# A change to a kernel

A Trainium2 kernel in raw Bass. Each change is traced through the code before it is run; then its result is given, and at the end why.

## The inputs

From the reference program:

~~~python
kernel_name = 'mk_audio_tower_d1_tok_audfeat512_r4_9cf363'
~~~

The reference program's inputs, by name, type and shape:

~~~text
x: float32 [64, 750, 2]
L0_tok_W: float32 [256, 128]
L0_tok_b: float32 [128]
L0_tok_gamma: float32 [128]
L0_tok_beta: float32 [128]
L0_attn_in_proj_w: float32 [384, 128]
L0_attn_in_proj_b: float32 [384]
L0_attn_out_proj_w: float32 [128, 128]
L0_attn_out_proj_b: float32 [128]
L0_attn_t: float32 [8]
L0_ffn_router_w: float32 [16, 128]
L0_ffn_gate_w: float32 [16, 128, 256]
L0_ffn_up_w: float32 [16, 128, 256]
L0_ffn_down_w: float32 [16, 256, 128]
~~~

## The kernel

This version passes the check below. Parts that the changes do not touch are left out, as marked.

~~~python
from contextlib import ExitStack
import numpy as np
import concourse.bass as bass
from concourse import mybir
F32 = mybir.dt.float32
U32 = mybir.dt.uint32
I32 = mybir.dt.int32
ALU = mybir.AluOpType
ACT = mybir.ActivationFunctionType
AX_X = mybir.AxisListType.X
P = 128
B = 64
S = 10
T = S // 2
D = 128
H = 8
DH = D // H
E = 16
F = 256
TOPK = 2
TOK = B * S
CHUNKS = S + 1
WROW = 2 * F + F
MAXB = TOK // P
NOV = (TOK * TOPK - E) // P
# ... lines 26 to 33 stand in the diff
FAR = -1e30
C_ID = 0
C_TRI = C_ID + P
C_ONE = C_TRI + P
C_HEAD = C_ONE + P
C_IOTA = C_HEAD + (2 * S - 1) * H
C_EBASE = C_IOTA + E
C_PAR = C_EBASE + TOPK * E
C_DIST = C_PAR + P
C_HALF = C_DIST + T * S
C_THR = C_HALF + T
C_BLK = C_THR + MAXB - 1
C_DST = C_BLK + NOV
C_TOK = C_DST + TOPK * T
C_WQKV = C_TOK + T
C_WOUT = C_WQKV + 3 * D
# ... lines 50 to 52 left out
C_END = C_BQKV + 3
def constants():
    p = np.arange(P)
    c = np.zeros((P, C_WQKV), np.float32)
    c[:, C_ID:C_ID + P] = np.eye(P)
    c[:, C_TRI:C_TRI + P] = p[:, None] < p[None, :]
# ... lines 59 to 65 stand in the diff
    c[:, C_HALF:C_HALF + T] = -0.5
    c[:, C_THR:C_THR + MAXB - 1] = P * np.arange(1, MAXB)
    c[:, C_BLK:C_BLK + NOV] = np.arange(NOV)
# ... lines 69 to 72 left out
def audio_tower(nc, first, rows_d, gb, t_head, table, toks, expert_w, out):
    with ExitStack() as ctx:
        def sb(name, shape, dt=F32):
            return ctx.enter_context(nc.sbuf_tensor(name, shape, dt))
        def sem(name):
            return ctx.enter_context(nc.semaphore(name))
        ps = ctx.enter_context(nc.psum_tensor("ps", [P, 8, 512], F32))
# ... lines 80 to 87 left out
        cst = sb("cst", [P, C_END])
        expW = sb("expW", [P, E * WROW])
# ... lines 90 to 99 left out
        hb = sb("hb", [P, T, D])
# ... lines 101 to 111 left out
        prod = sb("prod", [P, T, S * P])
        sT = sb("sT", [S * H, T, P])
        mx = sb("mx", [P, 2, H])
        den = sb("den", [P, 2, H])
        rden = sb("rden", [P, 2, H])
# ... lines 117 to 123 stand in the diff
        oh = sb("oh", [P, T, TOPK, E])
        count0 = sb("count0", [1, E])
        chosen = sb("chosen", [1, E])
# ... lines 127 to 129 left out
        spick = sb("spick", [P, T, TOPK, TOPK, E])
        slot = sb("slot", [P, T, TOPK], U32)
        ovm = sb("ovm", [1, E, MAXB - 1])
        nov = sb("nov", [1, E])
        novi = sb("novi", [1, E])
        eom = sb("eom", [1, NOV, E])
        eov = sb("eov", [1, NOV, E])
        eof = sb("eof", [1, NOV])
        eof2 = sb("eof2", [1, NOV])
        eob = sb("eob", [1, NOV])
        eor = sb("eor", [1, NOV])
# ... lines 141 to 161 stand in the diff
        in_ln = sem("in_ln")
        in_head = sem("in_head")
        in_table = sem("in_table")
        in_expert = sem("in_expert")
# ... lines 166 to 168 left out
        s_blank = sem("s_blank")
# ... lines 170 to 195 left out
        oT_ready = sem("oT_ready")
        a_ps = sem("a_ps")
# ... lines 198 to 204 stand in the diff
        wrc_ps = sem("wrc_ps")
        wrc_ready = sem("wrc_ready")
# ... lines 207 to 214 left out
        cnt_ps = sem("cnt_ps")
# ... lines 216 to 235 stand in the diff
        yt_ready = sem("yt_ready")
        comb_ps = sem("comb_ps")
        yb_in = [sem(f"yb_in{n}") for n in range(2)]
        fin_ready = sem("fin_ready")
        s_out = sem("s_out")
        ident = cst[:, C_ID:C_ID + P]
        outW = cst[:, C_WOUT:C_WOUT + D]
        routeW = cst[:, C_WROUTE:C_WROUTE + E]
        KEYS, VALUES, QUERIES = 0, 2, 6
# ... lines 245 to 256 stand in the diff
                query.rearrange("p (r b) -> p r b", r=2).unsqueeze(1).broadcast_to([P, b - a, 2, B]),
                kT[:, a * B:b * B].rearrange("p (k b) -> p k b", k=b - a).unsqueeze(2)
                .broadcast_to([P, b - a, 2, B]), ALU.mult)
# ... lines 260 to 271 left out
        def stream_ps(t):
# ... lines 273 to 281 stand in the diff
            sp.dma_start(xw[:, :], first).then_inc(in_first, 16)
            sp.dma_start(headT[:, :], t_head.partition_broadcast(2)).then_inc(in_head, 16)
            sp.wait_ge(s_blank, 2)
            sp.wait_ge(in_table, 16)
# ... lines 286 to 313 stand in the diff
            with sp.If(n_over > 1):
                with sp.Fori(1, NOV) as i:
# ... lines 316 to 331 stand in the diff
                nc.gpsimd.tensor_tensor(rstd[:, a:b], mve[:, a:b], cst[:, C_HALF + a:C_HALF + b],
# ... lines 333 to 337 left out
            nc.gpsimd.tensor_tensor(hb[:, :, :], h[:, :, :], gbo[:, 2, :].unsqueeze(1).broadcast_to([P, T, D]),
                                    ALU.add).then_inc(hb_ready, 1)
# ... lines 340 to 344 left out
            for t in range(T):
                pool.wait_ge(x2_ready, t + 1)
                nc.gpsimd.tensor_copy(pay[:, 1, t, 0:D], pay[:, 0, t, 0:D]).then_inc(twin_ready, 1)
                pool.wait_ge(w_ready, t + 1)
                pool.wait_ge(slot_ready, t + 1)
                for j in range(TOPK):
# ... lines 351 to 372 stand in the diff
            act.dma_start(tokB[0:1, :], rows_d).then_inc(in_rows, 16)
            act.dma_start(gbo[:, :, :].rearrange("p a d -> p (a d)"), gb.partition_broadcast(P)).then_inc(in_ln, 16)
            act.dma_start(cst[:, :], table).then_inc(in_table, 16)
# ... lines 376 to 381 left out
            nc.scalar.copy(wrc[:, :], ps[:, IDLE, 2 * P:2 * P + E]).then_inc(wrc_ready, 1)
            act.wait_ge(wor_ps, 1)
            nc.scalar.copy(wor[:, :], ps[:, IDLE, 3 * P:3 * P + E]).then_inc(wor_ready, 1)
            for t in range(0, T, 2):
                act.wait_ge(xnT_ps, t + 1)
                nc.scalar.copy(*twice(t)).then_inc(xnT_even, 1)
            act.wait_ge(qk_ps, 1)
            nc.scalar.activation(kT[:, :], ps[:, KEYS:KEYS + 2, :].rearrange("p a b -> p (a b)")[:, 0:TOK],
                                 ACT.Identity, bias=cst[:, C_BQKV + 1:C_BQKV + 2]).then_inc(k_ready, 1)
# ... lines 391 to 401 left out
            def take_heads(i):
                act.wait_ge(o_ps, i + 1)
                nc.scalar.activation(oT[:, i, :], ps[:, HEADS[i % 2], 0:P], ACT.Identity,
                                     bias=cst[:, C_BQKV + 2:C_BQKV + 3]).then_inc(oT_ready, 1)
            def take_residual():
                act.wait_ge(hbT_ps, 1)
                nc.scalar.copy(hbT[:, 0:4, :].rearrange("p t b -> p (t b)"), ps[:, HEADS[0], :])
                nc.scalar.copy(hbT[:, 4, :], ps[:, HEADS[1], 2 * P:3 * P]).then_inc(hbT_ready, 1)
            def normalised(t):
# ... lines 411 to 421 left out
                nc.scalar.activation(pay[:, 0, t, 0:D], stream_ps(t), ACT.Identity,
# ... lines 423 to 429 stand in the diff
                nc.scalar.activation(pay[:, 1, t, D + 1:D + 2], ed[:, t:t + 1], ACT.Copy,
                                     scale=pay[:, 0, t, D + 1:D + 2]).then_inc(w_ready, 1)
# ... lines 432 to 449 left out
            normalised(3)
# ... lines 451 to 491 stand in the diff
            def mark(ins):
                count[0] += 1
                ins.then_inc(dv, 1)
                return count[0]
            def need(step):
                dve.wait_ge(dv, step)
            nc.vector.memset(tokB[:, :], 0.0).then_inc(tokB_clear, 1)
# ... lines 499 to 505 stand in the diff
                    dve.wait_ge(proj_ps, t + 1)
                    got = mark(nc.vector.bn_stats(stats[:, t, :], ps[:, t, 0:D]))
# ... lines 508 to 514 left out
                nc.vector.tensor_scalar(mve[:, a:b], mv[:, a:b, 1], EPS_TOK, None, ALU.add).then_inc(var_ready, 1)
# ... lines 516 to 554 left out
            need(mark(nc.vector.tensor_tensor(
                bias[:, :, :].rearrange("r t (k h) -> r (t k) h", h=H),
# ... lines 557 to 563 stand in the diff
            def multiply(i, a, b):
                products(nc.vector, i, ps[:, QUERIES, i * P:(i + 1) * P], a, b).then_inc(prod_first, 1)
            def minus_max(i):
# ... lines 567 to 570 left out
                nc.vector.tensor_tensor(s, s, mx[:, b, :].unsqueeze(1).broadcast_to([P, S, H]),
                                        ALU.subtract).then_inc(sub_ready, 1)
# ... lines 573 to 589 left out
            def route(i):
# ... lines 591 to 595 left out
                nc.vector.tensor_tensor(
                    oh[:, i, :, :], cst[:, C_IOTA:C_IOTA + E].unsqueeze(1).broadcast_to([P, TOPK, E]),
                    topi[:, i, 0:TOPK].unsqueeze(2).broadcast_to([P, TOPK, E]), ALU.is_equal).then_inc(oh_ready, 1)
                nc.vector.tensor_tensor(gap[:, i:i + 1], top[:, i, 1:2], top[:, i, 0:1], ALU.subtract)
            def slots(t):
# ... lines 601 to 603 left out
                need(mark(nc.vector.tensor_tensor(
                    spick[:, t, :, :, :], oh[:, t, :, :].unsqueeze(2).broadcast_to([P, TOPK, TOPK, E]),
                    rank.unsqueeze(1).broadcast_to([P, TOPK, TOPK, E]), ALU.mult)))
# ... lines 607 to 612 stand in the diff
            minus_max(0)
# ... lines 614 to 625 left out
            weigh(3)
# ... lines 627 to 731 stand in the diff
            def keep_clock(n, bank=IDLE):
                for _ in range(n):
                    mm(ps[:, bank, 0:P], zeros[:, :], zeros[:, :], start=True, stop=True)
# ... lines 735 to 739 left out
            for t in range(T):
                mm(ps[:, t, 0:D], ones[:, :], tokB[:, 0:D], start=True, stop=False)
                for c in range(2):
                    a = (2 * t + c) * B
                    last = mm(ps[:, t, 0:D], xT[:, a:a + P], tokW[:, c, :], start=False, stop=(c == 1))
                last.then_inc(proj_ps, 1)
# ... lines 746 to 771 left out
            for k in range(S):
                last = values(k)
            last.then_inc(v_ps, 1)
            def scores(i, first=0, end=S):
# ... lines 776 to 786 left out
                for k in range(first, end):
# ... lines 788 to 790 left out
                    last = mm(o, cst[:, w:w + S * H], prod[:, i, k * P:(k + 1) * P], start=False, stop=(k == S - 1))
                if end == S:
                    last.then_inc(sT_ps, 1)
            def scores_T(i):
                pe.wait_ge(sT_ready, i + 1)
                nc.tensor.transpose(ps[:, SCORES[i], 0:S * H], sT[:, i, :],
                                    cst[0:S * H, C_ID:C_ID + S * H]).then_inc(scores_ps, 1)
            def residual_T():
                pe.wait_ge(q_ready, 1)
                pe.wait_ge(hb_ready, 1)
# ... lines 801 to 812 stand in the diff
                last.then_inc(o_ps, 1)
            def logits(i):
                mm(logits_ps(i), hbT[:, i, :], wrc[:, :], start=True, stop=False)
                pe.wait_ge(oT_ready, i + 1)
                mm(logits_ps(i), oT[:, i, :], wor[:, :], start=False, stop=True).then_inc(lg_ps, 1)
            def project(i):
                mm(stream_ps(i), ident, hb[:, i, :], start=True, stop=False)
                mm(stream_ps(i), oT[:, i, :], outW, start=False, stop=True).then_inc(a_ps, 1)
            def ranks(i):
                if i >= 1:
                    pe.wait_ge(slot_ready, i)
# ... lines 824 to 858 left out
            sum_keys(3)
# ... lines 860 to 947 stand in the diff
           L0_attn_out_proj_w, L0_attn_out_proj_b, L0_attn_t, L0_ffn_router_w, L0_ffn_gate_w,
# ... lines 949 to 961 left out
    data = {
        "first": _np.concatenate([x_t, tok_w], axis=1),
        "rows": _np.concatenate([_np.asarray(L0_tok_b), inb[:D]]).reshape(1, 2 * D),
        "gb": _np.concatenate([_np.asarray(v) for v in (L0_tok_gamma, L0_tok_beta, L0_attn_out_proj_b)]),
        "t_head": _np.asarray(L0_attn_t),
# ... lines 967 to 973 stand in the diff
    arrays, args = {}, []
    for name in _ARGS:
        v = a(data[name])
        arrays[name + "_dram"] = v
        args.append(nc.dram_tensor(name + "_dram", v.shape, _mybir.dt.from_np(v.dtype), kind="ExternalInput").ap())
# ... lines 979 to 982 left out
~~~

## The check

Each version is built for the chip and then run in the instruction-level simulator with its race detector on. The run must end, and the outputs must be finite and agree with the reference within bounds. A version can fail by a data race, a semaphore race, a deadlock, NaN or inf, wrong values, a read of memory that it has not written, or a refusal by the build. The simulator fills memory that was never written with NaN and refuses most reads of bytes that still belong to an earlier tile. The race detector takes semaphore waits and drains, with what follows from them, as order. Queue order serves between TensorE's matmuls and transposes, except in the row-tile case below; on another engine it does not order a compute instruction's write after an earlier compute instruction's read, whatever the distance. It also counts as data races, when nothing orders them, two engines on one PSUM bank and 32-partition quadrant, reads included; two matmuls from different row tiles of one tiling mode into one bank and quadrant; and two Pool instructions in which different Q7 cores both read or both write the same 16 partitions, the cores being counted from each operand's start partition. A wait on an engine's compute instruction covers its earlier compute instructions. Most reads of SBUF or PSUM bytes last written under another tensor's name are refused, padding included.

## Change 1, to the kernel above

~~~diff
--- before.py
+++ after.py
@@ -26,8 +26,9 @@
 BLK = E + 1
 ROWS = E * TOK
 ROW = D + 3
-TAIL = 4
-NBUF = 4
+TAIL = 5
+SENT = BLK - TAIL
+NEAR = 4
 FILL = 10
 EPS_TOK = 1e-3
 EPS_LN = 1e-5
@@ -59,7 +60,7 @@
     c[:, C_ONE:C_ONE + P] = 1.0
     c[:, C_HEAD + (S - 1) * H:C_HEAD + S * H] = (p[:, None] // DH == np.arange(H)[None, :]) * DH ** -0.5
     c[:, C_IOTA:C_IOTA + E] = np.arange(E)
-    c[0, C_EBASE:C_EBASE + E] = np.arange(E) * TOK
+    c[0, C_EBASE:C_EBASE + E] = np.arange(E) * TOK + 1
     c[0:2, C_PAR:C_PAR + P] = np.arange(2)[:, None] == p[None, :] // B
     q = 2 * np.arange(T)[None, :, None] + np.arange(2)[:, None, None]
     c[0:2, C_DIST:C_DIST + T * S] = (-(q - np.arange(S)[None, None, :]) ** 2.0).reshape(2, T * S)
@@ -117,7 +118,6 @@
         v = sb("v", [P, S * D])
         prodv = sb("prodv", [P, 3, S * D])
         oT = sb("oT", [P, T, P])
-        h2 = sb("h2", [P, T, D])
         pay = sb("pay", [P, TOPK, T, ROW])
         top = sb("top", [P, T, 8])
         topi = sb("topi", [P, T, 8], U32)
@@ -141,21 +141,22 @@
         eor2 = sb("eor2", [1, NOV])
         ctl = sb("ctl", [1, 1 + 2 * NOV], I32)
         blank = sb("blank", [P, FILL, ROW])
-        xs = sb("xs", [P, NBUF, ROW])
-        meta = sb("meta", [P, BLK + NOV, 3])
-        xsT = sb("xsT", [P, NBUF, P])
-        sg = sb("sg", [P, NBUF, F])
-        hid = sb("hid", [P, 2, F])
-        hidT = sb("hidT", [P, 2, 2, P])
-        ys = sb("ys", [P, NBUF, D])
-        yi = sb("yi", [P, NBUF], U32)
+        pose = sb("pose", [P, T, NEAR])
+        near = prod[:, 0:2, :].rearrange("p t c -> p (t c)").rearrange("p (t c) -> p t c", t=T)
+        xs = sb("xs", [P, BLK, ROW])
+        xsT = sb("xsT", [P, NEAR, P])
+        sg = sb("sg", [P, 3, F])
+        hidT = sb("hidT", [P, 3, F])
+        expO = sb("expO", [P, WROW])
+        ys = sb("ys", [P, SENT, D])
         yb = sb("yb", [P, T, TOPK, D])
-        iota = sb("iota", [P, TOK])
-        comb = sb("comb", [P, TAIL, TOK])
+        iota = sb("iota", [P, TOK + NEAR * P])
+        comb = prod[:, 2:T, :].rearrange("p t c -> p (t c)")[:, 0:TAIL * TOK].rearrange("p (n c) -> p n c", n=TAIL)
         yt = sb("yt", [P, TAIL, D])
         acc = sb("acc", [P, T, D])
         fin = sb("fin", [P, T, D])
-        disp = nc.dram_tensor("disp", [ROWS, ROW], F32).ap()
+        sent = nc.dram_tensor("sent", [ROWS + P, ROW], F32).ap()
+        disp = sent[1:1 + ROWS, :]
         ybuf = nc.dram_tensor("ybuf", [TOPK * TOK, D], F32).ap()
         in_first = sem("in_first")
         in_rows = sem("in_rows")
@@ -198,7 +199,6 @@
         al = sem("al")
         stats_ready = sem("stats_ready")
         x2_ready = sem("x2_ready")
-        h2_ready = sem("h2_ready")
         hbT_ps = sem("hbT_ps")
         hbT_ready = sem("hbT_ready")
         rs_ready = sem("rs_ready")
@@ -216,20 +216,22 @@
         slot_ready = sem("slot_ready")
         ctl_ready = sem("ctl_ready")
         s_disp = sem("s_disp")
-        xs_in = [sem(f"xs_in{u}") for u in range(NBUF)]
+        pose_ready = sem("pose_ready")
+        near_ready = sem("near_ready")
+        xg_ps = sem("xg_ps")
+        xg_ready = sem("xg_ready")
+        meta_in = sem("meta_in")
+        xs_in = [sem(f"xs_in{e}") for e in range(NEAR, BLK)]
+        over_in = sem("over_in")
         xs_over = sem("xs_over")
-        xs_used = sem("xs_used")
         xsT_ps = sem("xsT_ps")
         xsT_ready = sem("xsT_ready")
         g_ps = sem("g_ps")
         sg_ready = sem("sg_ready")
         hid_ready = sem("hid_ready")
-        hidT_ps = sem("hidT_ps")
-        hidT_ready = sem("hidT_ready")
         y_ps = sem("y_ps")
         y_ready = sem("y_ready")
-        y_taken = sem("y_taken")
-        y_out = [sem(f"y_out{u}") for u in range(NBUF)]
+        y_out = sem("y_out")
         in_toks = sem("in_toks")
         y_clear = sem("y_clear")
         comb_ready = sem("comb_ready")
@@ -245,12 +247,11 @@
         SCORES = (5, 0, 4, 3, 6)
         HEADS, ROUTE = (1, 7), 2
         IDLE = 5
-        FREED = 6
         ON_DVE = 3
-        GATE, ROWS_T, HID_T, RESULT = (0, 1, 3, 4), 5, 6, (7, 2)
-        FIRST_ROWS = (5, 6, 7)
+        NEAR_ROWS = 5
+        COMBINED = (0, 4)
+        GATE, ROWS_T, RESULT = (3, 6, 7), 2, (1, 5)
         HALVES = ((0, 3), (3, T))
-        SENT_Y = BLK - TAIL
         def products(engine, i, query, a=0, b=S):
             return engine.tensor_tensor(
                 prod[:, i, a * P:b * P].rearrange("p (k r b) -> p k r b", k=b - a, r=2),
@@ -273,9 +274,19 @@
             return ps[:, HEADS[t % 2], P:P + D]
         def ranks_ps():
             return ps[:, ROUTE, 0:TOPK * E]
-        OVER_ROWS = 3
         def combined(t):
-            return ps[:, (1, 5)[t // 4], (t % 4) * D:(t % 4 + 1) * D]
+            n = int(t >= HALVES[1][0])
+            c = (t - HALVES[n][0]) * D
+            return ps[:, COMBINED[n], c:c + D]
+        def base_matmuls(t):
+            nc.tensor.matmul(combined(t), ident, hb[:, t, :], start=t in (HALVES[0][0], HALVES[1][0]), stop=False,
+                             skip_group_check=True)
+            nc.tensor.matmul(combined(t), oT[:, t, :], outW, start=False, stop=True, skip_group_check=True)
+        def landed(engine, e):
+            if e < NEAR:
+                engine.wait_ge(meta_in, 16)
+            else:
+                engine.wait_ge(xs_in[e - NEAR], 16)
         block = ctx.enter_context(nc.Block())
         @block.sync
         def _(sp):
@@ -286,28 +297,28 @@
             sp.dma_start(disp.rearrange("(p n r) c -> p n (r c)", p=P, r=FILL),
                          blank[:, :, :].rearrange("p r c -> p (r c)").unsqueeze(1)
                          .broadcast_to([P, ROWS // P // FILL, FILL * ROW])).then_inc(s_filled, 16)
-            for g in range(0, E, NBUF):
-                sp.dma_start(expW[:, g * WROW:(g + NBUF) * WROW],
-                             expert_w[:, g * WROW:(g + NBUF) * WROW]).then_inc(in_expert, 16)
+            for g in range(0, E, 4):
+                sp.dma_start(expW[:, g * WROW:(g + 4) * WROW],
+                             expert_w[:, g * WROW:(g + 4) * WROW]).then_inc(in_expert, 16)
             sp.dma_start(iota[:, :], toks.partition_broadcast(P)).then_inc(in_toks, 16)
             sp.wait_ge(zeros_set, 1)
             sp.dma_start(ybuf.rearrange("(p n) c -> p n c", p=P),
                          zeros[:, :].unsqueeze(1).broadcast_to([P, TOPK * T, D])).then_inc(y_clear, 16)
             sp.wait_ge(s_disp, 16 * T * TOPK)
-            for u in range(NBUF):
-                sp.dma_start(xs[:, u, :], disp[u * TOK:u * TOK + P, :]).then_inc(xs_in[u], 16)
-            with sp.Fori(1, E // NBUF) as g:
-                for u in range(NBUF):
-                    row = sp.snap((g * NBUF + u) * TOK)
-                    sp.wait_ge(xs_used, g * NBUF + (u - NBUF + 1))
-                    sp.dma_start(xs[:, u, :], disp[bass.ds(row, P), :]).then_inc(xs_in[u], 16)
+            def rows_in(e):
+                sp.dma_start(xs[:, e, :], disp[e * TOK:e * TOK + P, :]).then_inc(xs_in[e - NEAR], 16)
+            rows_in(NEAR)
+            sp.dma_start(xs[:, 0:NEAR, D:ROW], disp.rearrange("(e r) c -> r e c", e=E)[0:P, 0:NEAR, D:ROW]
+                         ).then_inc(meta_in, 16)
+            for e in range(NEAR + 1, E):
+                rows_in(e)
             sp.wait_ge(ctl_ready, 1)
             n_over = sp.value_load(ctl[0:1, 0:1], min_val=0, max_val=NOV)
+            weights = sp.value_load(ctl[0:1, 1:2], min_val=0, max_val=E - 1) * WROW
             row = sp.value_load(ctl[0:1, 1 + NOV:2 + NOV], min_val=0, max_val=ROWS // P - 1) * P
-            sp.wait_ge(xs_used, E - NBUF + 1)
-            sp.dma_start(xs[:, 0, :], disp[bass.ds(row, P), :]).then_inc(xs_in[0], 16)
-            for u in range(NBUF):
-                sp.wait_ge(y_out[u], 16 * (SENT_Y // NBUF + (u < SENT_Y % NBUF)))
+            sp.dma_start(xs[:, E, :], disp[bass.ds(row, P), :]).then_inc(xs_in[E - NEAR], 16)
+            sp.dma_start(expO[:, :], expert_w[:, bass.ds(weights, WROW)]).then_inc(over_in, 16)
+            sp.wait_ge(y_out, 16 * SENT)
             yv = ybuf.rearrange("(p t j) c -> p t j c", p=P, j=TOPK)
             for n, (a, b) in enumerate(HALVES):
                 sp.dma_start(yb[:, a:b, :, :], yv[:, a:b, :, :]).then_inc(yb_in[n], 16)
@@ -316,16 +327,21 @@
                     with sp.If(i < n_over):
                         row = sp.snap(sp.value_load(ctl[0:1, bass.ds(i + (1 + NOV), 1)],
                                                     min_val=0, max_val=ROWS // P - 1) * P)
-                        sp.wait_ge(comb_ps, i + (TAIL - 1))
+                        weights = sp.snap(sp.value_load(ctl[0:1, bass.ds(i + 1, 1)],
+                                                        min_val=0, max_val=E - 1) * WROW)
+                        sp.wait_ge(comb_ps, 2 * i + 2 * (TAIL - 1))
                         sp.dma_start(xs[:, 0, :], disp[bass.ds(row, P), :]).then_inc(xs_over, 16)
-            sp.wait_ge(fin_ready, 1)
-            sp.dma_start(out.rearrange("b (t r) d -> r b t d", r=2)[0], fin[0:B, :, :]).then_inc(s_out, 16)
-            sp.wait_ge(s_out, 16 * 2)
+                        sp.dma_start(expO[:, :], expert_w[:, bass.ds(weights, WROW)]).then_inc(xs_over, 16)
+            for n, (a, b) in enumerate(HALVES):
+                sp.wait_ge(fin_ready, n + 1)
+                sp.dma_start(out.rearrange("b (t r) d -> r b t d", r=2)[0, :, a:b, :], fin[0:B, a:b, :]
+                             ).then_inc(s_out, 16)
+            sp.wait_ge(s_out, 16 * 4)
         @block.gpsimd
         def _(pool):
             nc.gpsimd.memset(blank[:, :, :], 0.0).then_inc(s_blank, 1)
             pool.wait_ge(s_blank, 1)
-            nc.gpsimd.memset(blank[:, :, D:ROW], float(4 * TOPK * TOK)).then_inc(s_blank, 1)
+            nc.gpsimd.memset(blank[:, :, D:ROW].bitcast(U32), 4 * TOPK * TOK).then_inc(s_blank, 1)
             pool.wait_ge(in_table, 16)
             def power(n, a, b):
                 pool.wait_ge(var_ready, n)
@@ -351,22 +367,15 @@
                     if j == 1:
                         pool.wait_ge(twin_ready, t + 1)
                     nc.gpsimd.indirect_dma_start(
-                        out=disp, out_offset=bass.IndirectOffsetOnAxis(ap=slot[:, t, j:j + 1], axis=0),
+                        out=sent, out_offset=bass.IndirectOffsetOnAxis(ap=slot[:, t, j:j + 1], axis=0),
                         in_=pay[:, j, t, :], in_offset=None).then_inc(s_disp, 16)
-            def scatter(u, done):
+            pool.wait_ge(y_clear, 16)
+            for e in range(SENT):
+                pool.wait_ge(y_ready, e + 1)
                 nc.gpsimd.indirect_dma_start(
-                    out=ybuf, out_offset=bass.IndirectOffsetOnAxis(ap=yi[:, u:u + 1], axis=0),
-                    in_=ys[:, u, :], in_offset=None, bounds_check=TOPK * TOK - 1,
-                    oob_is_err=False).then_inc(done, 16)
-            pool.wait_ge(y_clear, 16)
-            with pool.Fori(0, SENT_Y // NBUF) as g:
-                for u in range(NBUF):
-                    pool.wait_ge(y_ready, g * NBUF + (u + 1))
-                    pool.sem_inc(y_taken, 1)
-                    scatter(u, y_out[u])
-            for e in range(SENT_Y // NBUF * NBUF, SENT_Y):
-                pool.wait_ge(y_ready, e + 1)
-                scatter(e % NBUF, y_out[e % NBUF])
+                    out=ybuf, out_offset=bass.IndirectOffsetOnAxis(ap=xs[:, e, D:D + 1].bitcast(U32), axis=0),
+                    in_=ys[:, e, :], in_offset=None, bounds_check=TOPK * TOK - 1,
+                    oob_is_err=False).then_inc(y_out, 16)
         @block.scalar
         def _(act):
             act.wait_ge(tokB_clear, 1)
@@ -423,7 +432,6 @@
                                      bias=nmr[:, t:t + 1], scale=rstd[:, t:t + 1]).then_inc(x2_ready, 1)
                 act.wait_ge(al, 6 * t + 4)
                 nc.scalar.activation(ed1[:, t:t + 1], ed[:, t:t + 1], ACT.Ln, bias=ones[:, 0:1]).then_inc(al, 1)
-                nc.scalar.copy(h2[:, t, :], stream_ps(t)).then_inc(h2_ready, 1)
                 act.wait_ge(al, 6 * t + 5)
                 nc.scalar.activation(pay[:, 0, t, D + 1:D + 2], ed1[:, t:t + 1], ACT.Exp, scale=-1.0).then_inc(al, 1)
                 act.wait_ge(al, 6 * t + 6)
@@ -451,41 +459,36 @@
             take_heads(4)
             normalised(4)
             nc.scalar.activation(actw[:, :], ones[0:1, 0:1], ACT.Silu)
-            def take_rows(b, src, e, bank=ROWS_T):
-                act.wait_ge(xsT_ps, e + 1)
-                nc.scalar.copy(xsT[:, b, :], ps[:, bank, 0:P]).then_inc(xsT_ready, 1)
-                nc.scalar.copy(meta[:, bass.ds(e, 1), :].rearrange("p a c -> p (a c)"),
-                               xs[:, src, D:ROW]).then_inc(xs_used, 1)
+            def take_rows(e):
+                act.wait_ge(xsT_ps, e - NEAR + 1)
+                nc.scalar.copy(xsT[:, e % NEAR, :], ps[:, ROWS_T, 0:P]).then_inc(xsT_ready, 1)
             def silu(b, e):
                 act.wait_ge(g_ps, e + 1)
                 nc.scalar.activation(sg[:, b, :], ps[:, GATE[b], 0:F], ACT.Silu).then_inc(sg_ready, 1)
             def take_result(b, n, e):
                 act.wait_ge(y_ps, e + 1)
                 nc.scalar.copy(yt[:, n, :], ps[:, RESULT[b], 0:D]).then_inc(yt_ready, 1)
-            AHEAD = 3
-            for e in range(AHEAD):
-                take_rows(e, e, e, FIRST_ROWS[e])
-            with act.Fori(0, E // NBUF - 1) as g:
-                for u in range(NBUF):
-                    silu(u, g * NBUF + u)
-                    take_rows((u + AHEAD) % NBUF, (u + AHEAD) % NBUF, g * NBUF + (u + AHEAD))
-            for e in range(E - NBUF, BLK):
-                silu(e % NBUF, e)
-                if e + AHEAD < BLK:
-                    take_rows((e + AHEAD) % NBUF, (e + AHEAD) % NBUF, e + AHEAD)
-                if e - 2 >= SENT_Y:
-                    take_result(e % 2, e - 2 - SENT_Y, e - 2)
-            for e in range(BLK - 2, BLK):
-                take_result(e % 2, e - SENT_Y, e)
+            for e in range(2):
+                silu(e, e)
+            for e in range(BLK):
+                if e + 2 < BLK:
+                    silu((e + 2) % 3, e + 2)
+                if e >= SENT:
+                    take_result(e % 2, e - SENT, e)
+                if e + NEAR < BLK:
+                    take_rows(e + NEAR)
             n_over = act.value_load(ctl[0:1, 0:1], min_val=0, max_val=NOV)
             with act.If(n_over > 1):
                 with act.Fori(1, NOV) as i:
                     with act.If(i < n_over):
-                        take_rows(0, 0, i + E, OVER_ROWS)
+                        act.wait_ge(xsT_ps, i + (BLK - NEAR))
+                        nc.scalar.copy(xsT[:, 0, :], ps[:, ROWS_T, 0:P]).then_inc(xsT_ready, 1)
                         silu(0, i + E)
                         take_result(0, 0, i + E)
-            act.wait_ge(fin_ready, 1)
-            act.dma_start(out.rearrange("b (t r) d -> r b t d", r=2)[1], fin[B:P, :, :]).then_inc(s_out, 16)
+            for n, (a, b) in enumerate(HALVES):
+                act.wait_ge(fin_ready, n + 1)
+                act.dma_start(out.rearrange("b (t r) d -> r b t d", r=2)[1, :, a:b, :], fin[B:P, a:b, :]
+                              ).then_inc(s_out, 16)
         @block.vector
         def _(dve):
             count = [0]
@@ -499,7 +502,7 @@
             nc.vector.memset(zeros[:, :], 0.0).then_inc(zeros_set, 1)
             nc.vector.memset(eps[:, :], EPS_LN)
             nc.vector.memset(ones[:, :], 1.0).then_inc(ones_set, 1)
-            nc.vector.memset(ctl[:, :], 0).then_inc(hid_ready, 1)
+            nc.vector.memset(ctl[:, :], 0)
             dve.wait_ge(in_ln, 16)
             def centre(n, a, b):
                 for t in range(a, b):
@@ -557,7 +560,7 @@
                 cst[0:2, C_DIST:C_DIST + T * S].unsqueeze(2).broadcast_to([2, T * S, H]),
                 sig[:, 3, :].unsqueeze(1).broadcast_to([2, T * S, H]), ALU.mult)))
             nc.vector.tensor_scalar(bias[:, :, :], bias[:, :, :], FAR, None, ALU.max).then_inc(bias_ready, 1)
-            nc.vector.tensor_copy(pay[:, :, :, D], cst[:, C_DST:C_TOK].rearrange("p (j t) -> p j t", j=TOPK))
+            nc.vector.tensor_copy(pay[:, :, :, D].bitcast(U32), cst[:, C_DST:C_TOK].rearrange("p (j t) -> p j t", j=TOPK))
             nc.vector.tensor_copy(pay[:, :, :, D + 2], cst[:, C_TOK:C_WQKV].unsqueeze(1).broadcast_to([P, TOPK, T]))
             dve.wait_ge(qk_ps, 2)
             dve.wait_ge(k_ready, 1)
@@ -607,6 +610,16 @@
                 with nc.allow_low_precision(reason="row numbers: whole, below 2**24, so exact in fp32 and uint32"):
                     nc.vector.tensor_reduce(slot[:, t, :], spick[:, t, :, :, :].rearrange("p j i e -> p j (i e)"),
                                             AX_X, ALU.add).then_inc(slot_ready, 1)
+            def place(t):
+                nc.vector.tensor_reduce(pose[:, t, :], spick[:, t, :, :, 0:NEAR].rearrange("p j i e -> p e (j i)"),
+                                        AX_X, ALU.add).then_inc(pose_ready, 1)
+            def near_slots(t, a=0, b=NEAR):
+                dve.wait_ge(in_toks, 16)
+                dve.wait_ge(pose_ready, t + 1)
+                nc.vector.tensor_tensor(
+                    near[:, t, a * P:b * P].rearrange("p (e s) -> p e s", s=P),
+                    iota[:, TOK + a * P:TOK + b * P].rearrange("p (e s) -> p e s", s=P),
+                    pose[:, t, a:b].unsqueeze(2).broadcast_to([P, b - a, P]), ALU.is_equal).then_inc(near_ready, 1)
             for i in range(ON_DVE):
                 multiply(i, 0, S // 2)
                 multiply(i, S // 2, S)
@@ -627,105 +640,109 @@
             route(1)
             stream_stats(1)
             slots(0)
+            place(0)
+            near_slots(0)
             minus_max(4)
             softmax(4)
             weigh(4)
             route(2)
             stream_stats(2)
             slots(1)
+            place(1)
+            near_slots(1)
             route(3)
             stream_stats(3)
             slots(2)
+            place(2)
+            near_slots(2)
             slots(3)
+            place(3)
+            near_slots(3)
             route(4)
             stream_stats(4)
             slots(4)
-            dve.wait_ge(cnt_ps, 1)
-            cnt = ps[0:1, ROUTE, P:P + TOPK * E]
-            need(mark(nc.vector.tensor_copy(count0[:, :], cnt[:, 0:E])))
-            need(mark(nc.vector.tensor_tensor(chosen[:, :], count0[:, :], cnt[:, E:TOPK * E], ALU.add)))
-            need(mark(nc.vector.tensor_tensor(ovm[:, :, :], chosen[:, :].unsqueeze(2).broadcast_to([1, E, MAXB - 1]),
-                                              cst[0:1, C_THR:C_BLK].unsqueeze(1).broadcast_to([1, E, MAXB - 1]),
-                                              ALU.is_gt)))
-            need(mark(nc.vector.tensor_reduce(nov[:, :], ovm[:, :, :], AX_X, ALU.add)))
-            need(mark(nc.vector.tensor_tensor_scan(novi[:, :], cst[0:1, C_ONE:C_ONE + E], nov[:, :], 0.0,
-                                                   ALU.mult, ALU.add)))
-            mark(nc.vector.tensor_copy(ctl[0:1, 0:1], novi[0:1, E - 1:E]))
-            need(mark(nc.vector.tensor_tensor(
-                eom[:, :, :], novi[0:1, :].unsqueeze(1).broadcast_to([1, NOV, E]),
-                cst[0:1, C_BLK:C_BLK + NOV].unsqueeze(2).broadcast_to([1, NOV, E]), ALU.is_le)))
-            mark(nc.vector.tensor_tensor(eov[:, :, :], eom[:, :, :], nov[0:1, :].unsqueeze(1)
-                                         .broadcast_to([1, NOV, E]), ALU.mult))
-            need(mark(nc.vector.tensor_reduce(eof[:, :], eom[:, :, :], AX_X, ALU.add)))
-            mark(nc.vector.tensor_reduce(eob[:, :], eov[:, :, :], AX_X, ALU.add))
-            need(mark(nc.vector.tensor_scalar(eof2[:, :], eof[:, :], float(E - 1), None, ALU.min)))
-            mark(nc.vector.tensor_copy(ctl[0:1, 1:1 + NOV], eof2[:, :]))
-            need(mark(nc.vector.scalar_tensor_tensor(eor[:, :], eof2[:, :], float(MAXB), cst[0:1, C_BLK:C_BLK + NOV],
-                                                     ALU.mult, ALU.add)))
-            need(mark(nc.vector.tensor_tensor(eor2[:, :], eor[:, :], eob[:, :], ALU.subtract)))
-            need(mark(nc.vector.tensor_scalar(eor[:, :], eor2[:, :], 1.0, float(ROWS // P - 1), ALU.add, ALU.min)))
-            need(mark(nc.vector.tensor_copy(ctl[0:1, 1 + NOV:], eor[:, :])))
-            nc.vector.sem_inc(ctl_ready, 1)
+            place(4)
+            near_slots(4, 0, 1)
+            near_slots(4, 1, NEAR)
+            dve.wait_ge(xg_ps, 1)
+            nc.vector.tensor_copy(xsT[:, 0, :], ps[:, NEAR_ROWS, 0:P]).then_inc(xg_ready, 1)
+            dve.wait_ge(xg_ps, 2)
+            nc.vector.tensor_copy(xsT[:, 1:NEAR, :].rearrange("p e s -> p (e s)"),
+                                  ps[:, NEAR_ROWS, P:NEAR * P]).then_inc(xg_ready, 1)
+            def count_over():
+                dve.wait_ge(cnt_ps, 1)
+                cnt = ps[0:1, ROUTE, P:P + TOPK * E]
+                need(mark(nc.vector.tensor_copy(count0[:, :], cnt[:, 0:E])))
+                need(mark(nc.vector.tensor_tensor(chosen[:, :], count0[:, :], cnt[:, E:TOPK * E], ALU.add)))
+                need(mark(nc.vector.tensor_tensor(ovm[:, :, :], chosen[:, :].unsqueeze(2).broadcast_to([1, E, MAXB - 1]),
+                                                  cst[0:1, C_THR:C_BLK].unsqueeze(1).broadcast_to([1, E, MAXB - 1]),
+                                                  ALU.is_gt)))
+                need(mark(nc.vector.tensor_reduce(nov[:, :], ovm[:, :, :], AX_X, ALU.add)))
+                need(mark(nc.vector.tensor_tensor_scan(novi[:, :], cst[0:1, C_ONE:C_ONE + E], nov[:, :], 0.0,
+                                                       ALU.mult, ALU.add)))
+            def owners():
+                mark(nc.vector.tensor_copy(ctl[0:1, 0:1], novi[0:1, E - 1:E]))
+                need(mark(nc.vector.tensor_tensor(
+                    eom[:, :, :], novi[0:1, :].unsqueeze(1).broadcast_to([1, NOV, E]),
+                    cst[0:1, C_BLK:C_BLK + NOV].unsqueeze(2).broadcast_to([1, NOV, E]), ALU.is_le)))
+                mark(nc.vector.tensor_tensor(eov[:, :, :], eom[:, :, :], nov[0:1, :].unsqueeze(1)
+                                             .broadcast_to([1, NOV, E]), ALU.mult))
+                need(mark(nc.vector.tensor_reduce(eof[:, :], eom[:, :, :], AX_X, ALU.add)))
+            def over_rows():
+                mark(nc.vector.tensor_reduce(eob[:, :], eov[:, :, :], AX_X, ALU.add))
+                need(mark(nc.vector.tensor_scalar(eof2[:, :], eof[:, :], float(E - 1), None, ALU.min)))
+                mark(nc.vector.tensor_copy(ctl[0:1, 1:1 + NOV], eof2[:, :]))
+                need(mark(nc.vector.scalar_tensor_tensor(eor[:, :], eof2[:, :], float(MAXB), cst[0:1, C_BLK:C_BLK + NOV],
+                                                         ALU.mult, ALU.add)))
+                need(mark(nc.vector.tensor_tensor(eor2[:, :], eor[:, :], eob[:, :], ALU.subtract)))
+                need(mark(nc.vector.tensor_scalar(eor[:, :], eor2[:, :], 1.0, float(ROWS // P - 1), ALU.add, ALU.min)))
+                need(mark(nc.vector.tensor_copy(ctl[0:1, 1 + NOV:], eor[:, :])))
+                nc.vector.sem_inc(ctl_ready, 1)
             def gated(b, e):
                 dve.wait_ge(sg_ready, e + 1)
-                nc.vector.tensor_tensor(hid[:, b % 2, :], sg[:, b, :], ps[:, GATE[b], F:2 * F],
+                nc.vector.tensor_tensor(hidT[:, b, :], sg[:, b, :], ps[:, GATE[b], F:2 * F],
                                         ALU.mult).then_inc(hid_ready, 1)
-            def take_hidden(b, e):
-                dve.wait_ge(hidT_ps, e + 1)
-                nc.vector.tensor_copy(hidT[:, b, :, :].rearrange("p c s -> p (c s)"),
-                                      ps[:, HID_T, 0:F]).then_inc(hidT_ready, 1)
-            def result(b, u, e):
+            def result(e):
+                landed(dve, e)
                 dve.wait_ge(y_ps, e + 1)
-                nc.vector.tensor_copy(yi[:, u:u + 1], meta[:, bass.ds(e, 1), 0:1].rearrange("p a c -> p (a c)"))
-                nc.vector.tensor_scalar(ys[:, u, :], ps[:, RESULT[b], 0:D],
-                                        meta[:, bass.ds(e, 1), 1:2].rearrange("p a c -> p (a c)"), None,
+                nc.vector.tensor_scalar(ys[:, e, :], ps[:, RESULT[e % 2], 0:D], xs[:, e, D + 1:D + 2], None,
                                         ALU.mult).then_inc(y_ready, 1)
+            def spread(n, e):
+                nc.vector.tensor_scalar(comb[:, n, :], iota[:, 0:TOK], xs[:, e, D + 2:D + 3], xs[:, e, D + 1:D + 2],
+                                        ALU.is_equal, ALU.mult).then_inc(comb_ready, 1)
+            count_over()
             gated(0, 0)
-            for e in range(NBUF + 1):
-                gated((e + 1) % NBUF, e + 1)
-                take_hidden(e % 2, e)
-                if e >= 1:
-                    result((e - 1) % 2, (e - 1) % NBUF, e - 1)
-            def spread(n, e):
-                dve.wait_ge(xs_used, e + 1)
-                dve.wait_ge(in_toks, 16)
-                m = meta[:, bass.ds(e, 1), :].rearrange("p a c -> p (a c)")
-                nc.vector.tensor_scalar(comb[:, n, :], iota[:, :], m[:, 2:3], m[:, 1:2],
-                                        ALU.is_equal, ALU.mult).then_inc(comb_ready, 1)
-            def later(k, e):
-                if not (isinstance(e, int) and e + 1 >= BLK):
-                    gated((k + 2) % NBUF, e + 1)
-                take_hidden((k + 1) % 2, e)
-                if isinstance(e, int) and e - 1 >= SENT_Y:
-                    spread(e - 1 - SENT_Y, e - 1)
-                    return
-                dve.wait_ge(y_out[k], (e - (k + 1)) * (16 // NBUF))
-                result(k % 2, k, e - 1)
-            with dve.Fori(1, E // NBUF - 1) as g:
-                for k in range(NBUF):
-                    later(k, g * NBUF + (k + 1))
-            for k in range(NBUF):
-                later(k, E - NBUF + 1 + k)
-            spread(E - SENT_Y, E)
-            dve.wait_ge(h2_ready, T)
-            for n, (a, b) in enumerate(HALVES):
-                dve.wait_ge(yb_in[n], 16)
-                need(mark(nc.vector.tensor_tensor(acc[:, a:b, :], h2[:, a:b, :], yb[:, a:b, 0, :], ALU.add)))
-                summed = mark(nc.vector.tensor_tensor(acc[:, a:b, :], acc[:, a:b, :], yb[:, a:b, 1, :], ALU.add))
-            dve.wait_ge(comb_ps, TAIL)
+            owners()
+            gated(1, 1)
+            over_rows()
+            for e in range(BLK):
+                if e + 2 < BLK:
+                    gated((e + 2) % 3, e + 2)
+                if e < SENT:
+                    result(e)
+                if 0 <= e - 5 < TAIL:
+                    landed(dve, SENT + e - 5)
+                    spread(e - 5, SENT + e - 5)
             n_over = dve.value_load(ctl[0:1, 0:1], min_val=0, max_val=NOV)
             with dve.If(n_over > 1):
                 with dve.Fori(1, NOV) as i:
                     with dve.If(i < n_over):
                         gated(0, i + E)
-                        take_hidden(0, i + E)
-                        spread(0, i + E)
-                        dve.wait_ge(comb_ps, i + TAIL)
+                        dve.wait_ge(xs_over, i * 32)
+                        spread(0, 0)
+                        dve.wait_ge(comb_ps, 2 * i + 2 * TAIL)
                         nc.vector.tensor_copy(ctl[0:1, 1:2], ctl[0:1, 1:2])
-            need(summed)
-            nc.vector.tensor_tensor(fin[:, 0:4, :], acc[:, 0:4, :],
-                                    ps[:, 1, :].rearrange("p (t d) -> p t d", t=4), ALU.add)
-            nc.vector.tensor_tensor(fin[:, 4, :], acc[:, 4, :], combined(4), ALU.add).then_inc(fin_ready, 1)
+            added = []
+            for n, (a, b) in enumerate(HALVES):
+                dve.wait_ge(yb_in[n], 16)
+                added.append(mark(nc.vector.tensor_tensor(acc[:, a:b, :], yb[:, a:b, 0, :], yb[:, a:b, 1, :],
+                                                          ALU.add)))
+            for n, (a, b) in enumerate(HALVES):
+                dve.wait_ge(comb_ps, 2 * (TAIL - 1) + n + 1)
+                need(added[n])
+                nc.vector.tensor_tensor(fin[:, a:b, :], acc[:, a:b, :],
+                                        ps[:, COMBINED[n], 0:(b - a) * D].rearrange("p (t d) -> p t d", d=D),
+                                        ALU.add).then_inc(fin_ready, 1)
         @block.tensor
         def _(pe):
             mm = nc.tensor.matmul
@@ -801,12 +818,17 @@
                 for t in range(4):
                     nc.tensor.transpose(ps[:, HEADS[0], t * P:(t + 1) * P], hb[:, t, :], ident)
                 nc.tensor.transpose(ps[:, HEADS[1], 2 * P:3 * P], hb[:, 4, :], ident).then_inc(hbT_ps, 1)
+            def gather(t, a=0, b=NEAR):
+                pe.wait_ge(x2_ready, t + 1)
+                pe.wait_ge(near_ready, t + 1 + int(t == T - 1 and a > 0))
+                return mm(ps[:, NEAR_ROWS, a * P:b * P], pay[:, 0, t, 0:D], near[:, t, a * P:b * P],
+                          start=(t == 0), stop=(t == T - 1), skip_group_check=True)
             def sum_keys(i):
                 pe.wait_ge(wv_ready, i + 1)
                 if i < 2:
                     pe.wait_ge(hbT_ready, 1)
                 else:
-                    pe.wait_ge(h2_ready, i - 1)
+                    pe.wait_ge(x2_ready, i - 1)
                 for k in range(S):
                     last = mm(ps[:, HEADS[i % 2], 0:P], prodv[:, i % 3, k * P:(k + 1) * P], ident,
                               is_transpose=True, start=(k == 0), stop=(k == S - 1))
@@ -860,88 +882,89 @@
             logits(3)
             project(3)
             ranks(2)
+            for t in range(*HALVES[0]):
+                base_matmuls(t)
+            gather(0)
             sum_keys(4)
             ranks(3)
             logits(4)
             project(4)
+            gather(1)
+            gather(2)
             ranks(4)
-            pe.wait_ge(slot_ready, T)
+            for t in range(*HALVES[1]):
+                base_matmuls(t)
+            gather(3)
+            gather(4, 0, 1).then_inc(xg_ps, 1)
+            gather(4, 1, NEAR).then_inc(xg_ps, 1)
             for t in range(T):
                 last = mm(ps[:, ROUTE, P:P + TOPK * E], cst[:, C_ONE:C_ONE + P],
                           oh[:, t, :, :].rearrange("p j e -> p (j e)"), start=(t == 0), stop=(t == T - 1))
             last.then_inc(cnt_ps, 1)
-            keep_clock(16, FREED)
-            pe.wait_ge(h2_ready, T)
-            pe.wait_ge(in_expert, 16 * (E // NBUF))
-            def rows_T(src, e, landed, count, bank=ROWS_T):
-                pe.wait_ge(landed, count)
-                nc.tensor.transpose(ps[:, bank, 0:P], xs[:, src, 0:D], ident).then_inc(xsT_ps, 1)
-            def gate_up(b, e, w):
-                pe.wait_ge(xsT_ready, e + 1)
-                mm(ps[:, GATE[b], :], xsT[:, b, :], expW[:, bass.ds(w * WROW, 2 * F)],
-                   start=True, stop=True).then_inc(g_ps, 1)
-            def hidden_T(b, e):
-                pe.wait_ge(hid_ready, e + 2)
+            pe.wait_ge(in_expert, 16 * 4)
+            def gate_up(b, r, w):
+                for c in range(4):
+                    last = mm(ps[:, GATE[b], c * P:(c + 1) * P], w[:, c * P:(c + 1) * P], xsT[:, r, :],
+                              start=True, stop=True)
+                last.then_inc(g_ps, 1)
+            def down(b, r, w, e):
+                pe.wait_ge(hid_ready, e + 1)
                 for c in range(2):
-                    last = nc.tensor.transpose(ps[:, HID_T, c * P:(c + 1) * P],
-                                               hid[:, b, c * P:(c + 1) * P], ident)
-                last.then_inc(hidT_ps, 1)
-            def down(b, e, w):
-                pe.wait_ge(hidT_ready, e + 1)
-                for c in range(2):
-                    last = mm(ps[:, RESULT[b], 0:D], hidT[:, b, c, :],
-                              expW[:, bass.ds(w * WROW + (2 * F + c * D), D)], start=(c == 0), stop=(c == 1))
+                    last = mm(ps[:, RESULT[r], 0:D], hidT[:, b, c * P:(c + 1) * P],
+                              w[:, 2 * F + c * D:2 * F + (c + 1) * D], start=(c == 0), stop=(c == 1))
                 last.then_inc(y_ps, 1)
-            def combine(n, made, first=False):
+            def weights(e):
+                return expW[:, e * WROW:(e + 1) * WROW] if e < E else expO[:, :]
+            def block_gate_up(e):
+                if e < NEAR:
+                    pe.wait_ge(xg_ready, min(e, 1) + 1)
+                else:
+                    pe.wait_ge(xsT_ready, e - NEAR + 1)
+                if e == E:
+                    pe.wait_ge(over_in, 16)
+                gate_up(e % 3, e % NEAR, weights(e))
+            def block_down(e):
+                if 2 <= e < SENT + 2:
+                    pe.wait_ge(y_ready, e - 1)
+                elif e >= 2:
+                    pe.wait_ge(yt_ready, e - 1 - SENT)
+                if e == 1:
+                    pe.wait_ge(xg_ready, 2)
+                down(e % 3, e % 2, weights(e), e)
+            def rows_T(e):
+                if e > NEAR:
+                    pe.wait_ge(xsT_ready, e - NEAR)
+                landed(pe, e)
+                nc.tensor.transpose(ps[:, ROWS_T, 0:P], xs[:, e, 0:D], ident).then_inc(xsT_ps, 1)
+            def combine(n, made):
                 pe.wait_ge(yt_ready, made)
                 pe.wait_ge(comb_ready, made)
                 for t in range(T):
-                    last = mm(combined(t), comb[:, n, t * P:(t + 1) * P], yt[:, n, :], start=first and t % 4 == 0,
+                    last = mm(combined(t), comb[:, n, t * P:(t + 1) * P], yt[:, n, :], start=False,
                               stop=True, skip_group_check=True)
-                last.then_inc(comb_ps, 1)
-            def step(r, e):
-                in_loop = not isinstance(e, int)
-                n = r + 3
-                if in_loop or e + 3 < BLK:
-                    pe.wait_ge(xsT_ready, e + 3)
-                    rows_T(n % NBUF, e + 3, xs_in[n % NBUF], (e - r) * (16 // NBUF) + 16 * (n // NBUF + 1))
-                if in_loop or e + 2 < BLK:
-                    if in_loop or e >= 1:
-                        pe.wait_ge(hid_ready, e)
-                    gate_up((r + 2) % NBUF, e + 2, e + 2 if in_loop or e + 2 < E else owner0)
-                if in_loop or e >= 1:
-                    pe.wait_ge(hidT_ready, e)
-                hidden_T(r % 2, e)
-                if in_loop or e >= 1:
-                    down((r + 1) % 2, e - 1, e - 1)
-            rows_T(0, 0, xs_in[0], 16, FIRST_ROWS[0])
-            rows_T(1, 1, xs_in[1], 16, FIRST_ROWS[1])
-            gate_up(0, 0, 0)
-            rows_T(2, 2, xs_in[2], 16, FIRST_ROWS[2])
-            gate_up(1, 1, 1)
-            step(0, 0)
-            with pe.Fori(0, E // NBUF - 1) as g:
-                for k in range(NBUF):
-                    step(k + 1, g * NBUF + (k + 1))
-            step((E - 3) % NBUF, E - 3)
+                    if t + 1 in (HALVES[0][1], HALVES[1][1]):
+                        last.then_inc(comb_ps, 1)
+            block_gate_up(0)
+            block_gate_up(1)
+            for e in range(BLK):
+                if e + 2 < BLK:
+                    block_gate_up(e + 2)
+                block_down(e)
+                if e + NEAR < BLK:
+                    rows_T(e + NEAR)
+                if e - 1 >= SENT:
+                    combine(e - 1 - SENT, e - SENT)
+            combine(TAIL - 1, TAIL)
             pe.wait_ge(ctl_ready, 1)
             n_over = pe.value_load(ctl[0:1, 0:1], min_val=0, max_val=NOV)
-            owner0 = pe.value_load(ctl[0:1, 1:2], min_val=0, max_val=E - 1)
-            for e in range(E - 2, BLK):
-                step(e % NBUF, e)
-                if e - 2 >= SENT_Y:
-                    combine(e - 2 - SENT_Y, e - 1 - SENT_Y, e - 2 == SENT_Y)
-            down(0, E, owner0)
-            for n in range(TAIL - 2, TAIL):
-                combine(n, n + 1)
             with pe.If(n_over > 1):
                 with pe.Fori(1, NOV) as i:
                     with pe.If(i < n_over):
-                        owner = pe.value_load(ctl[0:1, bass.ds(i + 1, 1)], min_val=0, max_val=E - 1)
-                        rows_T(0, i + E, xs_over, i * 16, OVER_ROWS)
-                        gate_up(0, i + E, owner)
-                        hidden_T(0, i + E)
-                        down(0, i + E, owner)
+                        pe.wait_ge(xs_over, i * 32)
+                        nc.tensor.transpose(ps[:, ROWS_T, 0:P], xs[:, 0, 0:D], ident).then_inc(xsT_ps, 1)
+                        pe.wait_ge(xsT_ready, i + (BLK - NEAR))
+                        gate_up(0, 0, expO)
+                        down(0, 0, expO, i + E)
                         combine(0, i + TAIL)
 _ARGS = ["first", "rows", "gb", "t_head", "table", "toks", "expert_w"]
 def kernel(x, L0_tok_W, L0_tok_b, L0_tok_gamma, L0_tok_beta, L0_attn_in_proj_w, L0_attn_in_proj_b,
@@ -967,7 +990,8 @@
         "table": _np.concatenate([constants(), _np.asarray(L0_attn_in_proj_w).T, _np.asarray(L0_attn_out_proj_w).T,
                                   _np.asarray(L0_ffn_router_w).T, _np.asarray(L0_attn_out_proj_w),
                                   inb.reshape(3, D).T], axis=1),
-        "toks": _np.arange(TOK, dtype=_np.float32),
+        "toks": _np.concatenate([_np.arange(TOK), (_np.arange(NEAR)[:, None] * TOK + _np.arange(P)[None, :] + 1).ravel()]
+                                ).astype(_np.float32),
         "expert_w": _np.concatenate(ex, axis=2).reshape(P, E * WROW),
     }
     nc = _bacc.Bacc("TRN2", target_bir_lowering=False, num_devices=1)
~~~

### Trace

1. Hunks in order.
 - Constants: TAIL=5, SENT=12, NEAR=4; BLK=17.
 - `C_EBASE` gains 1.
 - `h2` and `h2_ready` go.
 - Buffers: `near` and `comb` become views of `prod`; `xs` holds 17 blocks, `ys` 12; `meta`, `hid` and `yi` go; `expO`, `pose` and `sent` come; `disp` is `sent[1:1+ROWS]`.
 - Semaphores: `pose_ready`, `near_ready`, `xg_ps`, `xg_ready`, `meta_in`, 13 `xs_in`, `over_in`, one `y_out`.
 - Banks: NEAR_ROWS 5, COMBINED (0,4), GATE (3,6,7), ROWS_T 2, RESULT (1,5).
 - SP: row loads unrolled, `expO` loaded, output in halves.
 - Pool: uint32 blanks, 12 scatters. ACT: loops unrolled.
 - DVE: `place`, `near_slots`, two bank-5 copies, new tail. PE: `base_matmuls`, `gather`, transposed gate/up.
 - Host: `toks` gets 512 more values.

2. Views. `near` flattens prod 0:2 to 2560 = 5*512 columns. `comb` takes 3200 of 3840 columns of prod 2:5. They are disjoint and stay under the name `prod`. `near_slots(0)` stands after `minus_max(0)` and `minus_max(1)` should have passed by then; their inner waits are partly left out, but scores reach DVE only through the PE transposes that follow the product matmuls. By the first `spread`, all five softmaxes are done on DVE. No fault shows.

3. Space. Growth: xs +6812, ys +4096, expO +3072, iota +2048, hidT +1024, yt +512, pose +80. Shrinkage: comb 10240, h2 2560, hid 2048, sg 1024, meta 312, yi 16. The net is +1444 bytes. The largest tensors printed are expW at 49152 and prod at 25600, so nothing is close to the limit.

4. Row numbers. The base is e*640+1, so slot 1 is row 0 of `disp`; the largest index, 10240, is inside ROWS+P. `pose` sums oh*rank over j and i, giving the slot or 0. The iota values are e*640+s+1, never 0, so an unselected token matches nothing and ranks of 128 or more match nothing either. The `pose` read follows `pose_ready`. This produces correct one-hot columns.

5. Metadata as uint32. The destination is stored through `.bitcast(U32)` in `pay`; DMA carries the bits, and the scatter reads `xs[:, e, D:D+1].bitcast(U32)`. Blanks hold 5120 > 1279 and are dropped. Blank weight and token bits are a tiny finite float, and those rows have zero data, so no NaN arises. Pool reaches xs column D through `y_ready`, behind `landed(dve, e)`.

6. Residual. `base_matmuls(0)` starts bank 0; t=1 and t=2 find clear bits and overwrite, then accumulate. t=3 starts bank 4. `combine` uses start=False, hence adds. No printed later user of banks 0 and 4 starts a group there. `ranks(2)` waits `slot_ready` 2, which is after `minus_max(4)` and `weigh(4)`, so the score reads of banks 0, 4 and 5 are behind it. This holds.

7. Gather into bank 5. `gather(0)` has start=True over 512 columns; t=1..3 add. The product is [tokens,D].T @ [tokens,slots] = [D,slots], the right form for xsT. `near_ready` reaches 4 after t=3, 5 after `near_slots(4, 0, 1)`, 6 after `near_slots(4, 1, NEAR)`. The PE waits are 5 and 6, each matching.

8. Now the split end of that group. PE issues:
 `gather(4, 0, 1).then_inc(xg_ps, 1)`
 `gather(4, 1, NEAR).then_inc(xg_ps, 1)`
 The first writes bank 5 columns 0:128, the second bank 5 columns 128:512, both on all 128 partitions. DVE does `dve.wait_ge(xg_ps, 1)` and then `nc.vector.tensor_copy(xsT[:, 0, :], ps[:, NEAR_ROWS, 0:P])`. Is the second matmul ordered against this read?
 From the PE side, its waits are `x2_ready` 5 and `near_ready` 6. `near_ready` 6 comes from a DVE instruction before the copy, so it does not cover the copy; no wait on `xg_ready` precedes this matmul. From the DVE side, value 1 is met by the first gather alone, and the wait for 2 follows the first copy. Neither direction is ordered.
 The columns are disjoint, but the Trainium skill's PSUM page says that a TensorE write and a VectorE read in one bank and quadrant collide even at disjoint columns, and the guard must go by bank and quadrant. The check counts exactly this as a data race. It is met on every input, since this code is unconditional.

9. Could another wait close it? `xg_ready` is waited on only in `block_gate_up` and `block_down`, after the second gather in PE's stream. DVE has already passed `near_ready` 6 when it waits for `xg_ps` 1. The overlap window is real: the second gather streams 384 columns right after the first. The finding stands.

10. Remaining bank reuse. cnt in bank 2 is read in `count_over()` before `gated(0, 0)`; `rows_T(4)` follows `block_down(0)`, which waits `hid_ready` 1. The removed `slot_ready` T wait is covered by `near_ready` 5, which is behind `slots(4)`. Bank 5's first result, block 1, waits `xg_ready` 2. GATE for block e+2 reuses the bank of e-1, whose `hid_ready` e was waited on in `block_down(e-1)`.

11. Loop waits. At e=0, PE makes g(2), down(0), rows_T(4); ACT does silu(2), then take_rows(4); DVE does gated(2), result(0). At e=2, g(4) needs `xsT_ready` 1, given in ACT trip 0. At e=13, `combine(0,1)` needs `yt_ready` 1 from ACT trip 12 and `comb_ready` 1 from DVE trip 5. At e=16, down(16) needs `yt_ready` 3, result 14. No cycle. `comb_ps` reaches 10 after five combines, matching 2*(TAIL-1)+2. `y_out` is waited on only at its total of 192.

12. Gate/up layout. Chunks 0,1 are gate and 2,3 up, each [F-chunk, slots]; `hidT` chunk c serves directly as the stationary operand of `down`, with weights at 2F+c*D. Operands are legal: one PSUM input per DVE instruction.

13. Weighing: arithmetic, space and waits of the new tail look sound. The certain fault is step 8, the DVE copy of bank 5 columns 0:128 unordered with `gather(4, 1, NEAR)` writing the same bank and quadrants. It comes before the expert blocks. The forecast is a data race.

Verdict before the run: it fails with a data race (chance of passing: 5 in 100).

### Result

The version failed with a data race.

~~~text
PsumBankConflict: PSUM bank conflict (core 0): DVE READ(ps) and the earlier PE WRITE(ps) both use PSUM bank 5, partitions 0-31, and nothing orders them: the earlier instruction is PE instruction #237 and engine DVE is only synchronized with PE instructions through #236.
Prior Instruction I-1309 :  PE Matmult wait:S[near_ready]>=6 out=[dt.float32@ps_set+2688:[[4096, 128], [1, 384]]] in=[dt.float32@prod_set+2176:[[6400, 128], [1, 384]], dt.float32@pay_set+524:[[1310, 128], [1, 128]]] start_tensor_calc=False stop_tensor_calc=True tile_size=(128, 128) tile_position=(0, 0)  update:S[xg_ps]++1
Current Instruction I-841 : DVE TensorCopy wait:S[xg_ps]>=1 out=[dt.float32@xsT_set:[[512, 128], [1, 128]]] in=[dt.float32@ps_set+2560:[[4096, 128], [1, 128]]]  update:S[xg_ready]++1
~~~

## Trying a fix

Step 8 found this fault: PE #237 is `gather(4, 1, NEAR)`, waiting `near_ready` 6; I-841 is the DVE copy admitted by `xg_ps` 1, which covers only #236. Both use bank 5. Raising that wait to 2 orders the copy and keeps the split gather.

~~~diff
--- before.py
+++ after.py
@@ -665,5 +665,5 @@
             near_slots(4, 0, 1)
             near_slots(4, 1, NEAR)
-            dve.wait_ge(xg_ps, 1)
+            dve.wait_ge(xg_ps, 2)
             nc.vector.tensor_copy(xsT[:, 0, :], ps[:, NEAR_ROWS, 0:P]).then_inc(xg_ready, 1)
             dve.wait_ge(xg_ps, 2)
~~~

Value 2 comes from the second gather, so both bank 5 copies follow every gather. No cycle arises: `near_ready` 6 is given before the copy, and `xg_ready` is awaited only after both gathers. Block 1 still waits `xg_ready` 2 before reusing bank 5. The second wait is merely redundant. The main risk is a fault in the expert tail, or at a left-out line, that this early stop hid; the printed counts there agree. Chance of passing: 80 in 100.

The patched version passed the check.

The run confirms that waiting for `xg_ps` 2 orders the copy; the patched version was not run on a chip. This cures the fault: both gathers are finished before DVE reads bank 5. It gives up the early copy beside the 384-column matmul, and the second wait is now redundant. Another place is PE: waiting for `xg_ready` 1 before the second gather would hold that matmul back instead.

## Why change 1 failed

The deciding rule is in the check's text and on the Trainium skill's PSUM page: two engines are kept apart by bank and quadrant, even at disjoint columns.

Before the change, the first three blocks' rows went to banks 5, 6 and 7 through `FIRST_ROWS`. Each had its own transpose, and ACT waited for that transpose's count in `xsT_ps`, so among these three a later transpose wrote another bank than the one being read. Block 3's transpose, which reused bank 5, first waited for `xsT_ready` 3, that is, until all three copies were done.

The result on a chip could be wrong too. The skill page reports status 1004 and wrong data for colliding readers when the accesses overlap. The overlap itself was not run.

The trace in hindsight. Step 8 decided it and named the very pair; step 9 rightly found no covering wait. The recount confirms the net 1444 bytes, index 10240, blank value 5120, `comb_ps` 10 and `y_out` 192. Step 2 rested partly on left-out waits. Step 3's "nothing is close to the limit" was a guess, since the full total was never formed. The failing run settles the bank 5 pair. The patched version's pass supports the checks of space, the `prod` views, the residual base and the loop waits, because it keeps those lines.

To carry over. When a matmul into one PSUM bank is split so that another engine can start on the first part, check that the later part does not write the same bank and quadrant while that read may run; disjoint columns do not separate them.
